# Block scoping and the kernel's closing waits on the output stores

A Trainium2 kernel in raw Bass, reviewed for correctness before it was run.

## The reference

~~~python
import numpy as np
import jax
import jax.numpy as jnp
def _softmax(x, axis=-1):
    return jax.nn.softmax(x, axis=axis)
def _gelu(x):
    return jax.nn.gelu(x, approximate=True)
def _silu(x):
    return jax.nn.silu(x)
def _sigmoid(x):
    return jax.nn.sigmoid(x)
def _layernorm(x, axis=-1, eps=1e-05):
    m = jnp.mean(x, axis=axis, keepdims=True)
    v = jnp.var(x, axis=axis, keepdims=True)
    return (x - m) / jnp.sqrt(v + eps)
def _scatter_add(tgt, idx, src, axis=0):
    return tgt.at[idx].add(src)
def _segment_sum(src, seg, n):
    return jax.ops.segment_sum(src, seg, n)
kernel_name = 'mk_cond_resid_d1_seqx_r2_3a2dba'
def setup_inputs(seed: int=0):
    np.random.seed(seed)
    _w = jnp.asarray
    def _rec_inputs():
        import jax
        import jax.numpy as jnp
        _rk = jax.random.key(seed)
        x = -7.109e-05 + 0.9999 * jax.random.normal(jax.random.fold_in(_rk, 1), (128, 128, 1024), jnp.float32)
        _lenS = 128 - jax.random.randint(jax.random.fold_in(_rk, 7), (128,), 0, max(1, 128 // 4) + 1, jnp.int32)
        _lenS2 = 128 - jax.random.randint(jax.random.fold_in(_rk, 8), (128,), 0, max(1, 128 // 4) + 1, jnp.int32)
        itok_B_0_7 = jax.random.randint(jax.random.fold_in(_rk, 11), (128,), 0, 8, jnp.int32)
        return (x, itok_B_0_7)
    x, itok_B_0_7 = _rec_inputs()
    def _L0_cond_setup():
        import jax, jax.numpy as jnp
        import numpy as np
        B, C, D, T, N_SUBJECTS = (128, 128, 128, 1024, 8)
        key = jax.random.key(seed)
        kx, ks, kw = jax.random.split(key, 3)
        x = jax.random.normal(kx, (B, C, T), dtype=jnp.float32)
        subjects = jax.random.randint(ks, (B,), 0, N_SUBJECTS, dtype=jnp.int64)
        weights = jax.random.normal(kw, (N_SUBJECTS, C, D), dtype=jnp.float32) * (1.0 / C ** 0.5)
        return {'x': x, 'subjects': subjects, 'weights': weights}
    _L0_cond_all = _L0_cond_setup()
    _L0_cond_in = {k: v for k, v in _L0_cond_all.items() if k in ('weights',)}
    del _L0_cond_all
    return {'x': x, 'itok_B_0_7': itok_B_0_7, 'L0_cond_weights': _L0_cond_in['weights']}
def reference(x, itok_B_0_7, L0_cond_weights):
    import jax
    import jax.numpy as jnp
    def _L0_cond_ref(x, subjects, weights):
        import jax, jax.numpy as jnp
        import numpy as np
        B, C, D, T, N_SUBJECTS = (128, 128, 128, 1024, 8)
        w = weights[subjects]
        out = jnp.einsum('bct,bcd->bdt', x, w)
        return out
    x = x + _L0_cond_ref(x, itok_B_0_7, L0_cond_weights)
    return x
_drawn_inputs = setup_inputs
def setup_inputs(seed=0):
    import zlib
    import numpy as np
    out = dict(_drawn_inputs(seed))
    spreads = {}
    factors = {}
    for name, (base, spread) in spreads.items():
        noise = np.random.default_rng([zlib.crc32(name.encode()), seed]).standard_normal(out[name].shape)
        drawn = base * np.exp(spread * noise) if base else spread * noise
        out[name] = jnp.asarray(drawn.astype(out[name].dtype))
    for name, factor in factors.items():
        out[name] = (out[name] * factor).astype(out[name].dtype)
    return out
~~~

## The kernel before

This version passed the check below.

~~~python
from contextlib import ExitStack
import concourse.bass as bass
from concourse import mybir
ALU = mybir.AluOpType
F32 = mybir.dt.float32
I32 = mybir.dt.int32
TILES_PER_TURN = 16
SPAN = 2
PSUM_BUFS = 2
SELECT_BUFS = 4
BANK = 512
DMA = 16
HALF = 64
QUARTER = 32
SIDE = 8
def subject_mix_kernel(nc: bass.Bass, x: bass.AP, subjects: bass.AP, weights: bass.AP, out: bass.AP):
    samples, channels, times = x.shape
    n_subjects, _, mixed = weights.shape
    row = 2 * times
    tiles = samples // 2
    turns = tiles // TILES_PER_TURN
    banks = times // BANK
    wide = 2 * mixed
    pairs = SIDE // 2
    quarters = channels // QUARTER
    assert channels == mixed == 2 * HALF and banks * BANK == times
    assert n_subjects * channels == SIDE * channels and 2 * wide == BANK and n_subjects == 2 * quarters
    assert turns * TILES_PER_TURN == tiles and TILES_PER_TURN % SELECT_BUFS == 0
    x_rows = x.rearrange("b (q e) t -> (b q) (e t)", e=2).rearrange("(t p) f -> p t f", p=channels)
    out_rows = out.rearrange("b (q e) t -> (b q) (e t)", e=2).rearrange("(t p) f -> p t f", p=channels)
    with ExitStack() as ctx:
        def sem(name):
            return ctx.enter_context(nc.semaphore(name))
        ring = ctx.enter_context(nc.sbuf_tensor("ring", [channels, TILES_PER_TURN, row], F32))
        loaded = ctx.enter_context(nc.sbuf_tensor("loaded", [channels, SIDE * mixed], F32))
        table = ctx.enter_context(nc.sbuf_tensor("table", [channels, n_subjects, wide], F32))
        ones = ctx.enter_context(nc.sbuf_tensor("ones", [channels, pairs * 2 * HALF], F32))
        pick = ctx.enter_context(nc.sbuf_tensor("pick", [channels, pairs, 2, 2, HALF], F32))
        unit = ctx.enter_context(nc.sbuf_tensor("unit", [channels, wide], F32))
        selected = ctx.enter_context(nc.sbuf_tensor("selected", [channels, SELECT_BUFS, wide], F32))
        subject_row = ctx.enter_context(nc.sbuf_tensor("subject_row", [1, samples], I32))
        products = ctx.enter_context(nc.psum_tensor("products", [mixed, PSUM_BUFS, 2, times], F32))
        weights_by_pair = products[:, 0].rearrange("p g t -> p (g t)")
        subjects_loaded = sem("subjects_loaded")
        weights_loaded = sem("weights_loaded")
        ones_ready = sem("ones_ready")
        pick_ready = sem("pick_ready")
        pick_doubled = sem("pick_doubled")
        unit_ready = sem("unit_ready")
        weights_spread = sem("weights_spread")
        table_ready = sem("table_ready")
        weights_selected = [sem(f"weights_selected{s}") for s in range(TILES_PER_TURN)]
        x_loaded = [sem(f"x_loaded{s}") for s in range(0, TILES_PER_TURN, SPAN)]
        stored = [sem(f"stored{s}") for s in range(0, TILES_PER_TURN, SPAN)]
        product_ready = [sem(f"product_ready{s}") for s in range(TILES_PER_TURN)]
        even_drained = [sem(f"even_drained{s}") for s in range(TILES_PER_TURN)]
        odd_drained = [sem(f"odd_drained{s}") for s in range(TILES_PER_TURN)]
        def ahead(s, buffers):
            return int(s >= TILES_PER_TURN - buffers)
        block = ctx.enter_context(nc.Block())
        @block.sync
        def _(sp):
            sp.dma_start(loaded[:], weights.rearrange("n (h l) d -> (n h) (l d)", l=SIDE)).then_inc(weights_loaded, DMA)
            for s in range(0, TILES_PER_TURN, SPAN):
                sp.dma_start(ring[:, s:s + SPAN], x_rows[:, s:s + SPAN, :]).then_inc(x_loaded[s // SPAN], DMA)
            with sp.Fori(0, turns - 1) as turn:
                for s in range(0, TILES_PER_TURN, SPAN):
                    tile = turn * TILES_PER_TURN + s
                    sp.wait_ge(stored[s // SPAN], turn * DMA + DMA)
                    sp.dma_start(ring[:, s:s + SPAN], x_rows[:, bass.ds(tile + TILES_PER_TURN, SPAN), :]
                                 ).then_inc(x_loaded[s // SPAN], DMA)
        @block.gpsimd
        def _(pool):
            nc.gpsimd.memset(ones[:], 1.0).then_inc(ones_ready, 1)
            pool.wait_ge(ones_ready, 1)
            for j in range(quarters):
                part = slice(j * QUARTER, (j + 1) * QUARTER)
                if j:
                    pool.wait_ge(pick_ready, j)
                nc.gpsimd.affine_select(pick[part, :, :, 0, :], ones[part, :], [[1, pairs], [-HALF, 2], [-1, HALF]],
                                        ALU.is_equal, 0.0, base=0, channel_multiplier=4).then_inc(pick_ready, 1)
            pool.wait_ge(pick_ready, quarters)
            for g in range(2):
                part = slice(g * HALF, (g + 1) * HALF)
                if g:
                    pool.wait_ge(unit_ready, g)
                nc.gpsimd.affine_select(unit[part, :], ones[part, :wide], [[1, 2], [-1, mixed]],
                                        ALU.is_equal, 0.0, base=0, channel_multiplier=2).then_inc(unit_ready, 1)
            pool.wait_ge(subjects_loaded, DMA)
            pool.wait_ge(table_ready, 2)
            with pool.Fori(0, turns) as turn:
                for s in range(TILES_PER_TURN):
                    k = s % SELECT_BUFS
                    tile = turn * TILES_PER_TURN + s
                    for g in range(2):
                        part = slice(g * HALF, (g + 1) * HALF)
                        subject = pool.value_load(subject_row[0:1, bass.ds(2 * tile + g, 1)]).with_bounds(
                            min_val=0, max_val=n_subjects - 1)
                        if g == 0:
                            pool.wait_ge(product_ready[(s - SELECT_BUFS) % TILES_PER_TURN], turn + 1)
                        nc.gpsimd.tensor_copy(selected[part, k:k + 1, :],
                                              table[part, bass.ds(subject, 1), :]).then_inc(weights_selected[s], 1)
        @block.tensor
        def _(pe):
            for s in range(TILES_PER_TURN - SELECT_BUFS, TILES_PER_TURN):
                pe.sem_inc(product_ready[s], 1)
            pe.wait_ge(pick_ready, quarters)
            pe.wait_ge(pick_doubled, 1)
            pe.wait_ge(weights_loaded, DMA)
            for n in range(2):
                for r in range(pairs):
                    for j in range(quarters):
                        part = slice(j * QUARTER, (j + 1) * QUARTER)
                        at = j * BANK + n * wide
                        last = nc.tensor.matmul(
                            weights_by_pair[:, at:at + wide],
                            pick[part, r, n].rearrange("p g q -> p (g q)"),
                            loaded[part, r * wide:(r + 1) * wide],
                            start=(r == 0), stop=(r == pairs - 1))
            last.then_inc(weights_spread, 1)
            with pe.Fori(0, turns) as turn:
                for s in range(TILES_PER_TURN):
                    k, b = s % SELECT_BUFS, s % PSUM_BUFS
                    last_user = (s - PSUM_BUFS) % TILES_PER_TURN
                    if s % SPAN == 0:
                        pe.wait_ge(x_loaded[s // SPAN], turn * DMA + DMA)
                    pe.wait_ge(weights_selected[s], 2 * turn + 2)
                    for n in range(banks):
                        for e in range(2):
                            for g in range(2):
                                part = slice(g * HALF, (g + 1) * HALF)
                                if n == 0 and e == 0:
                                    pe.wait_ge((even_drained, odd_drained)[g][last_user], 2 * turn + 2)
                                last = nc.tensor.matmul(
                                    products[:, b, g, n * BANK:(n + 1) * BANK],
                                    selected[part, k, e * mixed:(e + 1) * mixed],
                                    ring[part, s, e * times + n * BANK:e * times + (n + 1) * BANK],
                                    start=(e == 0), stop=(e == 1))
                    last.then_inc(product_ready[s], 1)
        @block.vector
        def _(dve):
            for s in range(TILES_PER_TURN - PSUM_BUFS, TILES_PER_TURN):
                dve.sem_inc(even_drained[s], 2)
            dve.wait_ge(pick_ready, quarters)
            nc.vector.tensor_copy(pick[:, :, :, 1, :], pick[:, :, :, 0, :]).then_inc(pick_doubled, 1)
            dve.wait_ge(unit_ready, 2)
            dve.wait_ge(weights_spread, 1)
            for e in range(2):
                nc.vector.tensor_tensor(
                    table[:, :, e * mixed:(e + 1) * mixed].rearrange("p n (b m) -> p n m b", b=2),
                    weights_by_pair.rearrange("p (n e m b) -> p n e m b", n=n_subjects, e=2, b=2)[:, :, e],
                    unit[:, e * mixed:(e + 1) * mixed].rearrange("p (m b) -> p m b", b=2).unsqueeze(1).to_broadcast(
                        [channels, n_subjects, HALF, 2]),
                    ALU.add).then_inc(table_ready, 1)
            with dve.Fori(0, turns) as turn:
                for s in range(TILES_PER_TURN):
                    dve.wait_ge(product_ready[s], turn + 1 + ahead(s, SELECT_BUFS))
                    for b in range(2):
                        nc.vector.tensor_copy(ring[0:HALF, s, b * times:(b + 1) * times],
                                              products[b * HALF:(b + 1) * HALF, s % PSUM_BUFS, 0, :]
                                              ).then_inc(even_drained[s], 1)
        @block.scalar
        def _(act):
            act.dma_start(subject_row[:], subjects.rearrange("(a b) -> a b", a=1)).then_inc(subjects_loaded, DMA)
            for s in range(TILES_PER_TURN - PSUM_BUFS, TILES_PER_TURN):
                act.sem_inc(odd_drained[s], 2)
            with act.Fori(0, turns) as turn:
                for s in range(TILES_PER_TURN):
                    tile = turn * TILES_PER_TURN + s
                    act.wait_ge(product_ready[s], turn + 1 + ahead(s, SELECT_BUFS))
                    for b in range(2):
                        nc.scalar.copy(ring[HALF:channels, s, b * times:(b + 1) * times],
                                       products[b * HALF:(b + 1) * HALF, s % PSUM_BUFS, 1, :]
                                       ).then_inc(odd_drained[s], 1)
                    if s % SPAN == SPAN - 1:
                        act.wait_ge(odd_drained[s], 2 * turn + 2 + 2 * ahead(s, PSUM_BUFS))
                        act.wait_ge(even_drained[s], 2 * turn + 2 + 2 * ahead(s, PSUM_BUFS))
                        at = s - SPAN + 1
                        act.dma_start(out_rows[:, bass.ds(tile - SPAN + 1, SPAN), :],
                                      ring[:, at:s + 1]).then_inc(stored[s // SPAN], DMA)
            for s in range(0, TILES_PER_TURN, SPAN):
                act.wait_ge(stored[s // SPAN], turns * DMA)
def kernel(x, itok_B_0_7, L0_cond_weights):
    import numpy as np
    import concourse.bacc as bacc
    from concourse.bass_utils import run_bass_kernel_spmd
    nc = bacc.Bacc("TRN2", target_bir_lowering=False, num_devices=1)
    inputs = {"x": np.ascontiguousarray(x), "subjects": np.ascontiguousarray(itok_B_0_7),
              "weights": np.ascontiguousarray(L0_cond_weights)}
    handles = [nc.dram_tensor(name, a.shape, mybir.dt.from_np(a.dtype), kind="ExternalInput").ap()
               for name, a in inputs.items()]
    out = nc.dram_tensor("out", inputs["x"].shape, F32, kind="ExternalOutput").ap()
    subject_mix_kernel(nc, *handles, out)
    result = run_bass_kernel_spmd(nc, [inputs], core_ids=[0])
    return result.results[0]["out"]
~~~

## The change

The five engine programs now live in an explicit `with nc.Block() as block:` that closes before the end of the kernel. The waits for the last output stores move out of the ScalarE program and follow the block, issued through `nc.scalar`. The engines can then leave the block while the last transfers are still in flight, and the kernel still ends only once every store has landed. Arithmetic, buffers and all other synchronisation stay as they were.

~~~diff
--- before.py
+++ after.py
@@ -56,131 +56,131 @@
         even_drained = [sem(f"even_drained{s}") for s in range(TILES_PER_TURN)]
         odd_drained = [sem(f"odd_drained{s}") for s in range(TILES_PER_TURN)]
         def ahead(s, buffers):
             return int(s >= TILES_PER_TURN - buffers)
-        block = ctx.enter_context(nc.Block())
-        @block.sync
-        def _(sp):
-            sp.dma_start(loaded[:], weights.rearrange("n (h l) d -> (n h) (l d)", l=SIDE)).then_inc(weights_loaded, DMA)
-            for s in range(0, TILES_PER_TURN, SPAN):
-                sp.dma_start(ring[:, s:s + SPAN], x_rows[:, s:s + SPAN, :]).then_inc(x_loaded[s // SPAN], DMA)
-            with sp.Fori(0, turns - 1) as turn:
+        with nc.Block() as block:
+            @block.sync
+            def _(sp):
+                sp.dma_start(loaded[:], weights.rearrange("n (h l) d -> (n h) (l d)", l=SIDE)).then_inc(weights_loaded, DMA)
                 for s in range(0, TILES_PER_TURN, SPAN):
-                    tile = turn * TILES_PER_TURN + s
-                    sp.wait_ge(stored[s // SPAN], turn * DMA + DMA)
-                    sp.dma_start(ring[:, s:s + SPAN], x_rows[:, bass.ds(tile + TILES_PER_TURN, SPAN), :]
-                                 ).then_inc(x_loaded[s // SPAN], DMA)
-        @block.gpsimd
-        def _(pool):
-            nc.gpsimd.memset(ones[:], 1.0).then_inc(ones_ready, 1)
-            pool.wait_ge(ones_ready, 1)
-            for j in range(quarters):
-                part = slice(j * QUARTER, (j + 1) * QUARTER)
-                if j:
-                    pool.wait_ge(pick_ready, j)
-                nc.gpsimd.affine_select(pick[part, :, :, 0, :], ones[part, :], [[1, pairs], [-HALF, 2], [-1, HALF]],
-                                        ALU.is_equal, 0.0, base=0, channel_multiplier=4).then_inc(pick_ready, 1)
-            pool.wait_ge(pick_ready, quarters)
-            for g in range(2):
-                part = slice(g * HALF, (g + 1) * HALF)
-                if g:
-                    pool.wait_ge(unit_ready, g)
-                nc.gpsimd.affine_select(unit[part, :], ones[part, :wide], [[1, 2], [-1, mixed]],
-                                        ALU.is_equal, 0.0, base=0, channel_multiplier=2).then_inc(unit_ready, 1)
-            pool.wait_ge(subjects_loaded, DMA)
-            pool.wait_ge(table_ready, 2)
-            with pool.Fori(0, turns) as turn:
-                for s in range(TILES_PER_TURN):
-                    k = s % SELECT_BUFS
-                    tile = turn * TILES_PER_TURN + s
-                    for g in range(2):
-                        part = slice(g * HALF, (g + 1) * HALF)
-                        subject = pool.value_load(subject_row[0:1, bass.ds(2 * tile + g, 1)]).with_bounds(
-                            min_val=0, max_val=n_subjects - 1)
-                        if g == 0:
-                            pool.wait_ge(product_ready[(s - SELECT_BUFS) % TILES_PER_TURN], turn + 1)
-                        nc.gpsimd.tensor_copy(selected[part, k:k + 1, :],
-                                              table[part, bass.ds(subject, 1), :]).then_inc(weights_selected[s], 1)
-        @block.tensor
-        def _(pe):
-            for s in range(TILES_PER_TURN - SELECT_BUFS, TILES_PER_TURN):
-                pe.sem_inc(product_ready[s], 1)
-            pe.wait_ge(pick_ready, quarters)
-            pe.wait_ge(pick_doubled, 1)
-            pe.wait_ge(weights_loaded, DMA)
-            for n in range(2):
-                for r in range(pairs):
-                    for j in range(quarters):
-                        part = slice(j * QUARTER, (j + 1) * QUARTER)
-                        at = j * BANK + n * wide
-                        last = nc.tensor.matmul(
-                            weights_by_pair[:, at:at + wide],
-                            pick[part, r, n].rearrange("p g q -> p (g q)"),
-                            loaded[part, r * wide:(r + 1) * wide],
-                            start=(r == 0), stop=(r == pairs - 1))
-            last.then_inc(weights_spread, 1)
-            with pe.Fori(0, turns) as turn:
-                for s in range(TILES_PER_TURN):
-                    k, b = s % SELECT_BUFS, s % PSUM_BUFS
-                    last_user = (s - PSUM_BUFS) % TILES_PER_TURN
-                    if s % SPAN == 0:
-                        pe.wait_ge(x_loaded[s // SPAN], turn * DMA + DMA)
-                    pe.wait_ge(weights_selected[s], 2 * turn + 2)
-                    for n in range(banks):
-                        for e in range(2):
-                            for g in range(2):
-                                part = slice(g * HALF, (g + 1) * HALF)
-                                if n == 0 and e == 0:
-                                    pe.wait_ge((even_drained, odd_drained)[g][last_user], 2 * turn + 2)
-                                last = nc.tensor.matmul(
-                                    products[:, b, g, n * BANK:(n + 1) * BANK],
-                                    selected[part, k, e * mixed:(e + 1) * mixed],
-                                    ring[part, s, e * times + n * BANK:e * times + (n + 1) * BANK],
-                                    start=(e == 0), stop=(e == 1))
-                    last.then_inc(product_ready[s], 1)
-        @block.vector
-        def _(dve):
-            for s in range(TILES_PER_TURN - PSUM_BUFS, TILES_PER_TURN):
-                dve.sem_inc(even_drained[s], 2)
-            dve.wait_ge(pick_ready, quarters)
-            nc.vector.tensor_copy(pick[:, :, :, 1, :], pick[:, :, :, 0, :]).then_inc(pick_doubled, 1)
-            dve.wait_ge(unit_ready, 2)
-            dve.wait_ge(weights_spread, 1)
-            for e in range(2):
-                nc.vector.tensor_tensor(
-                    table[:, :, e * mixed:(e + 1) * mixed].rearrange("p n (b m) -> p n m b", b=2),
-                    weights_by_pair.rearrange("p (n e m b) -> p n e m b", n=n_subjects, e=2, b=2)[:, :, e],
-                    unit[:, e * mixed:(e + 1) * mixed].rearrange("p (m b) -> p m b", b=2).unsqueeze(1).to_broadcast(
-                        [channels, n_subjects, HALF, 2]),
-                    ALU.add).then_inc(table_ready, 1)
-            with dve.Fori(0, turns) as turn:
-                for s in range(TILES_PER_TURN):
-                    dve.wait_ge(product_ready[s], turn + 1 + ahead(s, SELECT_BUFS))
-                    for b in range(2):
-                        nc.vector.tensor_copy(ring[0:HALF, s, b * times:(b + 1) * times],
-                                              products[b * HALF:(b + 1) * HALF, s % PSUM_BUFS, 0, :]
-                                              ).then_inc(even_drained[s], 1)
-        @block.scalar
-        def _(act):
-            act.dma_start(subject_row[:], subjects.rearrange("(a b) -> a b", a=1)).then_inc(subjects_loaded, DMA)
-            for s in range(TILES_PER_TURN - PSUM_BUFS, TILES_PER_TURN):
-                act.sem_inc(odd_drained[s], 2)
-            with act.Fori(0, turns) as turn:
-                for s in range(TILES_PER_TURN):
-                    tile = turn * TILES_PER_TURN + s
-                    act.wait_ge(product_ready[s], turn + 1 + ahead(s, SELECT_BUFS))
-                    for b in range(2):
-                        nc.scalar.copy(ring[HALF:channels, s, b * times:(b + 1) * times],
-                                       products[b * HALF:(b + 1) * HALF, s % PSUM_BUFS, 1, :]
-                                       ).then_inc(odd_drained[s], 1)
-                    if s % SPAN == SPAN - 1:
-                        act.wait_ge(odd_drained[s], 2 * turn + 2 + 2 * ahead(s, PSUM_BUFS))
-                        act.wait_ge(even_drained[s], 2 * turn + 2 + 2 * ahead(s, PSUM_BUFS))
-                        at = s - SPAN + 1
-                        act.dma_start(out_rows[:, bass.ds(tile - SPAN + 1, SPAN), :],
-                                      ring[:, at:s + 1]).then_inc(stored[s // SPAN], DMA)
-            for s in range(0, TILES_PER_TURN, SPAN):
-                act.wait_ge(stored[s // SPAN], turns * DMA)
+                    sp.dma_start(ring[:, s:s + SPAN], x_rows[:, s:s + SPAN, :]).then_inc(x_loaded[s // SPAN], DMA)
+                with sp.Fori(0, turns - 1) as turn:
+                    for s in range(0, TILES_PER_TURN, SPAN):
+                        tile = turn * TILES_PER_TURN + s
+                        sp.wait_ge(stored[s // SPAN], turn * DMA + DMA)
+                        sp.dma_start(ring[:, s:s + SPAN], x_rows[:, bass.ds(tile + TILES_PER_TURN, SPAN), :]
+                                     ).then_inc(x_loaded[s // SPAN], DMA)
+            @block.gpsimd
+            def _(pool):
+                nc.gpsimd.memset(ones[:], 1.0).then_inc(ones_ready, 1)
+                pool.wait_ge(ones_ready, 1)
+                for j in range(quarters):
+                    part = slice(j * QUARTER, (j + 1) * QUARTER)
+                    if j:
+                        pool.wait_ge(pick_ready, j)
+                    nc.gpsimd.affine_select(pick[part, :, :, 0, :], ones[part, :], [[1, pairs], [-HALF, 2], [-1, HALF]],
+                                            ALU.is_equal, 0.0, base=0, channel_multiplier=4).then_inc(pick_ready, 1)
+                pool.wait_ge(pick_ready, quarters)
+                for g in range(2):
+                    part = slice(g * HALF, (g + 1) * HALF)
+                    if g:
+                        pool.wait_ge(unit_ready, g)
+                    nc.gpsimd.affine_select(unit[part, :], ones[part, :wide], [[1, 2], [-1, mixed]],
+                                            ALU.is_equal, 0.0, base=0, channel_multiplier=2).then_inc(unit_ready, 1)
+                pool.wait_ge(subjects_loaded, DMA)
+                pool.wait_ge(table_ready, 2)
+                with pool.Fori(0, turns) as turn:
+                    for s in range(TILES_PER_TURN):
+                        k = s % SELECT_BUFS
+                        tile = turn * TILES_PER_TURN + s
+                        for g in range(2):
+                            part = slice(g * HALF, (g + 1) * HALF)
+                            subject = pool.value_load(subject_row[0:1, bass.ds(2 * tile + g, 1)]).with_bounds(
+                                min_val=0, max_val=n_subjects - 1)
+                            if g == 0:
+                                pool.wait_ge(product_ready[(s - SELECT_BUFS) % TILES_PER_TURN], turn + 1)
+                            nc.gpsimd.tensor_copy(selected[part, k:k + 1, :],
+                                                  table[part, bass.ds(subject, 1), :]).then_inc(weights_selected[s], 1)
+            @block.tensor
+            def _(pe):
+                for s in range(TILES_PER_TURN - SELECT_BUFS, TILES_PER_TURN):
+                    pe.sem_inc(product_ready[s], 1)
+                pe.wait_ge(pick_ready, quarters)
+                pe.wait_ge(pick_doubled, 1)
+                pe.wait_ge(weights_loaded, DMA)
+                for n in range(2):
+                    for r in range(pairs):
+                        for j in range(quarters):
+                            part = slice(j * QUARTER, (j + 1) * QUARTER)
+                            at = j * BANK + n * wide
+                            last = nc.tensor.matmul(
+                                weights_by_pair[:, at:at + wide],
+                                pick[part, r, n].rearrange("p g q -> p (g q)"),
+                                loaded[part, r * wide:(r + 1) * wide],
+                                start=(r == 0), stop=(r == pairs - 1))
+                last.then_inc(weights_spread, 1)
+                with pe.Fori(0, turns) as turn:
+                    for s in range(TILES_PER_TURN):
+                        k, b = s % SELECT_BUFS, s % PSUM_BUFS
+                        last_user = (s - PSUM_BUFS) % TILES_PER_TURN
+                        if s % SPAN == 0:
+                            pe.wait_ge(x_loaded[s // SPAN], turn * DMA + DMA)
+                        pe.wait_ge(weights_selected[s], 2 * turn + 2)
+                        for n in range(banks):
+                            for e in range(2):
+                                for g in range(2):
+                                    part = slice(g * HALF, (g + 1) * HALF)
+                                    if n == 0 and e == 0:
+                                        pe.wait_ge((even_drained, odd_drained)[g][last_user], 2 * turn + 2)
+                                    last = nc.tensor.matmul(
+                                        products[:, b, g, n * BANK:(n + 1) * BANK],
+                                        selected[part, k, e * mixed:(e + 1) * mixed],
+                                        ring[part, s, e * times + n * BANK:e * times + (n + 1) * BANK],
+                                        start=(e == 0), stop=(e == 1))
+                        last.then_inc(product_ready[s], 1)
+            @block.vector
+            def _(dve):
+                for s in range(TILES_PER_TURN - PSUM_BUFS, TILES_PER_TURN):
+                    dve.sem_inc(even_drained[s], 2)
+                dve.wait_ge(pick_ready, quarters)
+                nc.vector.tensor_copy(pick[:, :, :, 1, :], pick[:, :, :, 0, :]).then_inc(pick_doubled, 1)
+                dve.wait_ge(unit_ready, 2)
+                dve.wait_ge(weights_spread, 1)
+                for e in range(2):
+                    nc.vector.tensor_tensor(
+                        table[:, :, e * mixed:(e + 1) * mixed].rearrange("p n (b m) -> p n m b", b=2),
+                        weights_by_pair.rearrange("p (n e m b) -> p n e m b", n=n_subjects, e=2, b=2)[:, :, e],
+                        unit[:, e * mixed:(e + 1) * mixed].rearrange("p (m b) -> p m b", b=2).unsqueeze(1).to_broadcast(
+                            [channels, n_subjects, HALF, 2]),
+                        ALU.add).then_inc(table_ready, 1)
+                with dve.Fori(0, turns) as turn:
+                    for s in range(TILES_PER_TURN):
+                        dve.wait_ge(product_ready[s], turn + 1 + ahead(s, SELECT_BUFS))
+                        for b in range(2):
+                            nc.vector.tensor_copy(ring[0:HALF, s, b * times:(b + 1) * times],
+                                                  products[b * HALF:(b + 1) * HALF, s % PSUM_BUFS, 0, :]
+                                                  ).then_inc(even_drained[s], 1)
+            @block.scalar
+            def _(act):
+                act.dma_start(subject_row[:], subjects.rearrange("(a b) -> a b", a=1)).then_inc(subjects_loaded, DMA)
+                for s in range(TILES_PER_TURN - PSUM_BUFS, TILES_PER_TURN):
+                    act.sem_inc(odd_drained[s], 2)
+                with act.Fori(0, turns) as turn:
+                    for s in range(TILES_PER_TURN):
+                        tile = turn * TILES_PER_TURN + s
+                        act.wait_ge(product_ready[s], turn + 1 + ahead(s, SELECT_BUFS))
+                        for b in range(2):
+                            nc.scalar.copy(ring[HALF:channels, s, b * times:(b + 1) * times],
+                                           products[b * HALF:(b + 1) * HALF, s % PSUM_BUFS, 1, :]
+                                           ).then_inc(odd_drained[s], 1)
+                        if s % SPAN == SPAN - 1:
+                            act.wait_ge(odd_drained[s], 2 * turn + 2 + 2 * ahead(s, PSUM_BUFS))
+                            act.wait_ge(even_drained[s], 2 * turn + 2 + 2 * ahead(s, PSUM_BUFS))
+                            at = s - SPAN + 1
+                            act.dma_start(out_rows[:, bass.ds(tile - SPAN + 1, SPAN), :],
+                                          ring[:, at:s + 1]).then_inc(stored[s // SPAN], DMA)
+        for s in range(0, TILES_PER_TURN, SPAN):
+            nc.scalar.wait_ge(stored[s // SPAN], turns * DMA)
 def kernel(x, itok_B_0_7, L0_cond_weights):
     import numpy as np
     import concourse.bacc as bacc
     from concourse.bass_utils import run_bass_kernel_spmd
~~~

## The check

The check is the build for the chip, then a run in the instruction-level simulator with its race detector on. The run must end, and the outputs must be finite and agree with the reference within bounds. The ways it can end:

A. it passes
B. a data race: two accesses to the same memory (SBUF, PSUM or DRAM) that nothing orders, a PSUM bank conflict among them
C. a semaphore race: a wait that different increments can meet, or an increment or clear that is not ordered with a wait and can change what the wait sees
D. deadlock or hang: instructions wait on each other for ever, whether the build finds the cycle, the simulator stops, or the run times out
E. NaN or inf turns up in an output or on the way
F. wrong values: finite, but they differ from the reference by more than the check allows
G. a read of memory that was never written or still holds another tile's data, or an access out of bounds
H. the build refuses the kernel: no space, an operand or instruction that the hardware rules do not allow, or a check of the builder such as low-precision accumulation
I. the chip stops the program with an error

## The review, before the run

**What changed.** Ignoring indentation, the five engine programs match line for line. `act.wait_ge(stored[s // SPAN], turns * DMA)` was the end of the ScalarE program. It is now `nc.scalar.wait_ge(...)` after the block has closed, still inside the `ExitStack`, so semaphores and tensors are still allocated.

**Counts for the moved waits.** There are 128 samples, so `tiles` is 64 and `turns` is 4. Each of the eight `stored` semaphores gets one store per turn, which is 4 × 16 = 64. The wait asks for `turns * DMA` = 64. Only the full sum of all four stores reaches it, so no partial set of engine increments can satisfy it early. `turns` is a Python integer, so the wait needs no loop register after the `Fori`.

**Order on ScalarE.** All stores are issued by `act.dma_start(out_rows...)` inside the block. The waits come later on the same engine, so they cannot block their own stores. No engine waits for anything ScalarE does after these waits, so they add no cycle.

**Ring reuse.** SP waits on `stored` for 16, 32 and 48 over its three trips before it reloads a slot. After turn 3 nothing writes `ring`, so the last stores may read it after the block closes. Nothing is allocated or written after the block, so freed tensors are not overwritten in flight.

**Loads.** `x_loaded` gets one prologue load and three loop loads. PE waits for 16, 32, 48 and 64.

**Drains before stores.** `odd_drained` and `even_drained` rise by 2 per turn, and slots 14 and 15 are pre-charged by 2. The store after s = 15 waits for 2·turn + 4. Stores at lower odd s wait for 2·turn + 2. Each drain engine runs in order, so waiting on the odd slot covers the even slot before it.

**PSUM reuse.** `products` fills all eight banks. Parity g of each buffer has its own two banks. PE waits on `last_user` for 2·turn + 2 before rewriting them, and the drains wait on `product_ready`. The table build reads `weights_by_pair` after `weights_spread`. The pool waits for `table_ready` of 2 before the first selection, and PE's first product needs that selection.

**Selection ring.** The pool waits on `product_ready[(s - 4) % 16]` for turn + 1. Slots 12 to 15 are pre-charged, and their drains wait one higher through `ahead`.

**Space.** SBUF is about 151 KiB per partition: `ring` 128, `table` 8, and `loaded`, `pick` and `selected` 4 each. There are 88 semaphores against the 256 on the core, of which some are reserved.

**Layout and numerics.** The identity is still folded into `table`, and the operands, fp32 type and accumulation flags are unchanged. The previous version passed with them.

**Least trusted place.** The weak point is the boundary between the end of the block and the release of the semaphores. Before, ScalarE could not leave the block until all stores had landed, so any closing barrier also ordered them before whatever follows. Now the other four engines may pass that boundary with the last stores pending, and only ScalarE waits.

If leaving `nc.semaphore` emitted a clear on another engine, that clear would be unordered with the store increments and with these waits. It would show as a semaphore race. No such clear is visible in the kernel: the contexts appear only as allocation and release, and no instruction is written after the waits. No wait or increment elsewhere touches `stored` after the block. The remaining doubt is builder behaviour that the code does not show.

The output is still protected: the run cannot end while ScalarE waits, and that wait covers every store.

Chances: A 0.56, B 0.05, C 0.24, D 0.07, E 0.01, F 0.02, G 0.01, H 0.03, I 0.01.

Forecast: A

## The result

The version passed the check. It also gave the right result on a Trainium2 chip.

## Why

**The edit.** Apart from indentation, the five engine programs read the same on both sides of the diff. The one moved piece is the loop of eight waits. It leaves the ScalarE program and becomes `nc.scalar.wait_ge(stored[s // SPAN], turns * DMA)` after the `with nc.Block() as block:` body. Before, the block was entered on `ctx` after every tensor and semaphore, so it also closed before they were released. The new form keeps that order, and the waits still lie inside the `ExitStack`.

**Count.** 128 samples give 64 tiles and 4 turns of 16. Each `stored` semaphore gets one store per turn, so its total is 4 × 16 = 64, and `turns * DMA` is 64. Only the full sum of all four stores meets the wait. A bound of `(turns - 1) * DMA` would have been met at 48, with the last store possibly still in flight (not run).

**No early fill.** The Trainium skill, "DMA: Bandwidth & Descriptors", warns that when two DMAs in flight share a semaphore, the later one's partial increments can satisfy a wait meant for the earlier. That does not arise here:
- The next store to a slot needs a new product.
- That product needs `pe.wait_ge(x_loaded[s // SPAN], turn * DMA + DMA)`.
- That load is issued only after `sp.wait_ge(stored[s // SPAN], turn * DMA + DMA)`.

So each `stored` semaphore has at most one store in flight, and the thresholds 16, 32 and 48 on SP are exact. The same chain keeps one load in flight per `x_loaded`.

**Placement.** In ScalarE's order the stores come first, inside the block, and the waits come last. The waits depend only on stores already issued, and no engine waits for anything after them. Placed ahead of the block, ScalarE would have waited on stores that stand later in its own stream, which is a deadlock (not run).

**Memory after the block.** After the last turn no instruction writes `ring`: SP's loop has only `turns - 1` trips, and the drains of a tile are awaited before its store. For s = 15 in the first turn that wait asks for 4, which is the pre-charge of 2 plus two copies. Stores in flight past the end of the block therefore read bytes that nothing changes. A write to `ring` placed between the block and the waits could have broken this (not run).

**PSUM.** `products` fills all eight banks. Each (buffer, g) pair owns two of them. PE rewrites them only after `pe.wait_ge((even_drained, odd_drained)[g][last_user], 2 * turn + 2)`, and the drains wait on `product_ready`. The edit touches none of this.

**What the evidence shows and does not.** The build accepted an engine wait issued outside the block, the run ended, and the race detector raised nothing. The chip also gave the right result. What the end of a block or the release of a semaphore emits is not printed here. Any such instructions caused no detected fault, but their nature is not settled. No timing is shown, so whether the move gains anything is open. Whether the check would have failed with the closing waits removed is not run.

## On a chip

A simulator pass alone leaves open how late the last stores land in HBM relative to the end of the program. Here the chip run gave the right result, and the Trainium skill, "DMA: Bandwidth & Descriptors", says that only the full count shows all data landed, which is what `turns * DMA` asks for. Nothing shown says how often the chip run was repeated.

## The review in hindsight

The forecast was right. The deciding step was the pair of checks on the moved waits: "Only the full sum of all four stores reaches it", and that they come "later on the same engine, so they cannot block their own stores". Together with the remark that nothing is allocated or written after the block, this covers what the printed code shows of the edit.

There is one gap. The review lists SP's thresholds 16, 32 and 48 without saying why a later store cannot fill an earlier threshold. The chain from `stored` to reload to product to next store gives the reason. The 0.24 for a semaphore race rests on a clear that no line shows, and the check reported no such race. The earlier version also closed its block before releasing the semaphores, since the block was entered last on the same `ExitStack`, but its waits stood inside the block, so its pass did not settle that doubt.

## What to carry to other kernels

When completion waits move past the end of a block, check that the awaited total equals all increments over all trips, that the waits follow the issuing instructions on their engine, that the semaphores and the source memory are still held, and that no other engine, now possibly past the block, clears those semaphores, writes the source or uses the stored data before the waits are met. For a semaphore shared by several DMAs, show at each intermediate wait that no DMA outside the awaited sum can be in flight before that sum has landed, or wait only for the full sum. When a diff is mostly indentation, compare the engine programs line by line first, so that the few moved instructions stand out.
